# A change to a kernel

A Trainium2 kernel in raw Bass. Each change is traced through the code before it is run; then its result is given, and at the end why.

## The inputs

From the reference program:

~~~python
kernel_name = 'mk_decoder_preln_d2_seqx_r8_7d42bb'
~~~

The reference program's inputs, by name, type and shape:

~~~text
x: float32 [2, 512, 128]
ctx_1024: float32 [2, 77, 128]
L0_attn_Wq: float32 [128, 128]
L0_attn_bq: float32 [128]
L0_attn_Wk: float32 [128, 128]
L0_attn_bk: float32 [128]
L0_attn_Wv: float32 [128, 128]
L0_attn_bv: float32 [128]
L0_attn_Wo: float32 [128, 128]
L0_attn_bo: float32 [128]
L0_attn_sample_idx: int32 [256]
L0_xattn_Wq: float32 [128, 128]
L0_xattn_bq: float32 [128]
L0_xattn_Wk: float32 [128, 128]
L0_xattn_bk: float32 [128]
L0_xattn_Wv: float32 [128, 128]
L0_xattn_bv: float32 [128]
L0_xattn_Wo: float32 [128, 128]
L0_xattn_bo: float32 [128]
L0_ffn_router_weight: float32 [16, 128]
L0_ffn_e_bias: float32 [16]
L0_ffn_gate_w: float32 [16, 64, 128]
L0_ffn_up_w: float32 [16, 64, 128]
L0_ffn_down_w: float32 [16, 128, 64]
L0_ffn_sh_gate_w: float32 [128, 128]
L0_ffn_sh_up_w: float32 [128, 128]
L0_ffn_sh_down_w: float32 [128, 128]
L1_attn_w_r: float32 [128, 128]
L1_attn_w_k: float32 [128, 128]
L1_attn_w_v: float32 [128, 128]
L1_attn_w_g: float32 [128, 128]
L1_attn_w_o: float32 [128, 128]
L1_attn_time_maa_k: float32 [128]
L1_attn_time_maa_v: float32 [128]
L1_attn_time_maa_r: float32 [128]
L1_attn_time_maa_g: float32 [128]
L1_attn_time_decay: float32 [16]
L1_attn_time_faaaa: float32 [16]
L1_attn_ln_g: float32 [128]
L1_attn_ln_b: float32 [128]
L1_xattn_W_q: float32 [128, 128]
L1_xattn_b_q: float32 [128]
L1_xattn_W_k: float32 [128, 128]
L1_xattn_b_k: float32 [128]
L1_xattn_W_v: float32 [128, 128]
L1_xattn_b_v: float32 [128]
L1_xattn_W_o: float32 [128, 128]
L1_xattn_b_o: float32 [128]
L1_ffn_router_w: float32 [4, 128]
L1_ffn_rn_g: float32 [128]
L1_ffn_rn_b: float32 [128]
L1_ffn_w1: float32 [4, 128, 256]
L1_ffn_ln_g: float32 [4, 256]
L1_ffn_ln_b: float32 [4, 256]
L1_ffn_w2: float32 [4, 256, 128]
L1_ffn_on_g: float32 [128]
L1_ffn_on_b: float32 [128]
~~~

## The kernel

This version passes the check below. Parts that the changes do not touch are left out, as marked.

~~~python
from contextlib import ExitStack
import concourse.bass as bass
from concourse import mybir
ALU = mybir.AluOpType
ACT = mybir.ActivationFunctionType
AXX = mybir.AxisListType.X
F32 = mybir.dt.float32
BF16 = mybir.dt.bfloat16
F32R = mybir.dt.float32r
I32 = mybir.dt.int32
U32 = mybir.dt.uint32
P = 128
D = 128
B, S = 2, 512
T = B * S
NT = T // P
CB = S // P
H, HD = 16, 8
NS = 256
TOPK = 31
SLOTS = 32
G = H // 4
NC = 77
NCP = NC + 1
HK = H * NC
NB = -(-HK // P)
VW = D + H
CW = 103
KP = 3 * CW
E, EG = 16, 4
NM = 9
FE, FH = 4, 256
NEG = -3.0e38
STRUCK = 2 * NEG / 3
ASCALE = HD ** -0.5
COLS = ["a_bq", "a_bk", "x0_bq", "x0_bk", "x1_bq", "x1_bk", "maa_k", "maa_v", "maa_r", "maa_g",
        "td", "rn_g", "rn_b", "hn_g", "hn_b"]
COL = {n: i for i, n in enumerate(COLS)}
NCOL = len(COLS) + 16
ROWS = ["a_bv", "a_bo", "x0_bv", "x0_bo", "x1_bv", "x1_bo", "on_g", "on_b"]
ROW = {n: i for i, n in enumerate(ROWS)}
WA = ["a_q", "a_k", "a_v", "a_o"]
WB = ["x0_q", "x0_k", "x0_v", "x0_o", "x1_q", "x1_k", "x1_v", "x1_o"]
WR = ["w_r", "w_k", "w_v", "w_g", "w_o"]
def build(nc, x, sidx, consts, small, selx, bdx, cols, rows, wa, wb, ctxt, wm, rw, wr, tdrow, urow, w1, w2, rwf, ebias, out):
    with ExitStack() as ctx:
        def sb(name, shape, dt=F32):
            return ctx.enter_context(nc.sbuf_tensor(name, shape, dt))
        made = {}
        def s(name):
            if name not in made:
                made[name] = ctx.enter_context(nc.semaphore(name))
            return made[name]
        ps = ctx.enter_context(nc.psum_tensor("ps", [P, 8, 512], F32))
# ... lines 55 to 72 left out
        w1_sb = wm_sb[:, 0:FE * FH]
        w2_sb = wm_sb[:, FE * FH:FE * FH + 8 * P]
        rw_sb = sb("rw_sb", [P, E + FE])
        eb_sb = sb("eb_sb", [P, E])
# ... lines 77 to 81 left out
        def col(n):
            return colsb[:, COL[n]:COL[n] + 1]
        def row(n):
            return rowsb[:, ROW[n] * P:(ROW[n] + 1) * P]
        def w(n):
            for names, t in ((WA, wa_sb), (WB, wb_sb), (WR, wr_sb)):
                if n in names:
                    i = names.index(n)
                    return t[:, i * P:(i + 1) * P]
# ... lines 91 to 93 left out
        KT = sb("KT", [P, B, S])
# ... lines 95 to 98 left out
        QT = big[:, 7168:8192].rearrange("p (b n) -> p b n", b=B)
# ... lines 100 to 104 left out
        def sb2(name, shape):
            with nc.sbuf_tensor(name + "_f", shape, F32) as plain:
                pass
            return plain, sb(name, shape, F32R)
# ... lines 109 to 113 left out
        QH, QL, KH, KL = range(4)
# ... lines 115 to 130 left out
        lamc = sb("lamc", [P, 4])
        def xchunk(c, src):
            return src[:, c // CB, (c % CB) * P:(c % CB + 1) * P]
        def xnchunk(c):
            return xnT[:, c // CB, 1 + (c % CB) * P:1 + (c % CB + 1) * P]
# ... lines 136 to 138 left out
        PRE_ORDER = [(l, kind) for l in range(2) for kind in ("k", 0, 1)]
        KEYS_AT, PRE_AT, QROWS_AT = (1, 9, 17), (2, 6, 10, 14, 18, 22), (26, 29)
# ... lines 141 to 143 left out
        OH = bd[:, :].rearrange("p (c n) -> p c n", c=NT)
        OHT = big[:, 4096:8192].rearrange("p (c n) -> p c n", c=NT)
# ... lines 146 to 156 left out
        MT = attnT[0:32, :, :]
# ... lines 158 to 173 left out
        NPT = 12
        PTx = [aux[:, i * S:(i + 1) * S] for i in range(8)] + [big[:, 4096 + i * S:4096 + (i + 1) * S] for i in range(4)]
        rsx = big[:, 6144:6656]
        NAT_BANK = ((0, 2, 6, 0, 2, 6, 0, 2), (6, 4, 6, 4, 6, 4, 6, 4))
        MAX_BANK = (4, 7)
        MASK_PARTS = ((0, 0, 0, 103, 0), (1, 0, 103, 128, 0), (1, 25, 0, 78, 1), (2, 0, 78, 128, 1), (2, 50, 0, 53, 2))
        V_BANK, SUM_BANK, OUT_BANK = (4, 6), (5, 7), (5, 4)
# ... lines 181 to 193 left out
        GU_BANK = ((0, 2), (1, 3), (6, 7))
        W_BANK = (1, 3, 0, 2)
# ... lines 196 to 202 left out
        GT = aux[:, 2048:3072].rearrange("p (b n) -> p b n", b=B)
# ... lines 204 to 216 left out
        hn = [hn[0][:, c, :] for c in range(CB)] + [hn[1 + c // 2][:, c % 2, :] for c in range(CB)]
        hidT = big[:, 4096:8192].rearrange("p (k n) -> p k n", k=8)
        otm = aux[:, 1024:2048].rearrange("p (c n) -> p c n", c=NT)
        HB = (0, 2, 6)
        fsm = sb("fsm", [P, NT, FE])
        fw = sb("fw", [P, NT, FE])
        f1 = sb("f1", [P, NT])
        f2 = sb("f2", [P, NT])
# ... lines 225 to 232 left out
        def _(sp):
            for b in range(B):
                sp.dma_start(x_tm[:, b * CB:(b + 1) * CB, :], x_v[:, b * CB:(b + 1) * CB, :]).then_inc(s(f"x_in{b}"), 16)
                if b == 0:
                    sp.dma_start(cst[:, :], consts).then_inc(s("in_first"), 16)
                    sp.dma_start(sidx_i, sidx).then_inc(s("in_first"), 16)
                    sp.dma_start(sm[:, :], small).then_inc(s("in_first"), 16)
            sp.dma_start(wa_sb[:, :], wa).then_inc(s("in_attn"), 16)
            sp.dma_start(colsb[:, :], cols).then_inc(s("in_attn"), 16)
            sp.dma_start(rowsb[:, :], rows).then_inc(s("in_attn"), 16)
            sp.dma_start(ctxT[:, :, :], ctxt).then_inc(s("in_ctx"), 16)
            sp.dma_start(wb_sb[:, :], wb).then_inc(s("in_ctx"), 16)
            for c, r0, p0, p1, n in MASK_PARTS:
                sp.dma_start(headsum[r0:r0 + p1 - p0, c, :], bdx[p0:p1, n, 0:32]).then_inc(s("in_ctx"), 16)
            sp.dma_start(tdr[:, :], tdrow).then_inc(s("in_ctx"), 16)
            sp.dma_start(ur[:, :], urow).then_inc(s("in_ctx"), 16)
            sp.dma_start(rw_sb[:, 0:E], rw).then_inc(s("in_moe"), 16)
            sp.dma_start(eb_sb[:, :], ebias).then_inc(s("in_moe"), 16)
            sp.dma_start(wm_sb[:, :], wm).then_inc(s("in_moe"), 16)
            sp.dma_start(wr_sb[:, :], wr).then_inc(s("in_last"), 16)
            sp.dma_start(rw_sb[:, E:E + FE], rwf).then_inc(s("in_last"), 16)
            sp.wait_ge(s("x_up"), NT)
            sp.dma_start(sel_sb, selx).then_inc(s("in_sel"), 16)
            for b in range(B):
                sp.wait_ge(s(f"dn_ps{b}"), NM)
            sp.dma_start(w1_sb, w1).then_inc(s("in_late"), 16)
            sp.dma_start(w2_sb, w2).then_inc(s("in_late"), 16)
            for b in range(B):
                sp.wait_ge(s("final"), b + 1)
                sp.dma_start(out_v[:, b * CB:(b + 1) * CB, :], otm[:, b * CB:(b + 1) * CB, :]).then_inc(s("stored"), 16)
            sp.wait_ge(s("stored"), 16 * B)
        def wait_x(eng, k, c):
            if k == 0:
                eng.wait_ge(s(f"x_in{c // CB}"), 16)
            else:
                eng.wait_ge(s("x_up"), NT * (k - 1) + c + 1)
        @block.tensor
        def _(pe):
            mm, tr = nc.tensor.matmul, nc.tensor.transpose
            def keep_warm(n, bank):
                for _ in range(n):
                    mm(ps[:, bank, :], const16[:, 0:P], const16[:, 0:512], start=True, stop=True)
            def turn_batch(k, b, bank):
                for j in range(CB):
                    pe.wait_ge(s("xn"), NT * k + CB * b + j + 1)
                    i = tr(ps[:, bank, j * P:(j + 1) * P], xn_tm[:, CB * b + j, :], ident)
                i.then_inc(s("xnT_ps"), 1)
            def ln_transpose(k, sem="xn", out_sem="xnT_ps", bank=6):
                for b in range(B):
                    for j in range(CB):
                        pe.wait_ge(s(sem), NT * k + CB * b + j + 1)
                        i = tr(ps[:, bank + b, j * P:(j + 1) * P], xn_tm[:, CB * b + j, :], ident)
                    i.then_inc(s(out_sem), 1)
            pe.wait_ge(s("filled"), 1)
            keep_warm(24, 0)
            pe.wait_ge(s("in_first"), 16 * 3)
            ln_transpose(0)
# ... lines 290 to 308 left out
            def pre_groups():
                for i, (l, kind) in enumerate(PRE_ORDER):
                    if i:
                        pe.wait_ge(s("pre"), i)
                    if kind == "k":
                        r = mm(ps[:, 6, 0:B * NCP], w(f"x{l}_k"), ctxT[:, :, :].rearrange("p b n -> p (b n)"),
                               start=True, stop=True)
                    else:
                        pe.wait_ge(s("ctxrep"), 1)
                        for c in range(3):
# ... lines 319 to 323 left out
            def a_pack(m):
                b, g = m // G, m % G
                mm(ps[:, 6, :], sel4[:, QH, g * P:(g + 1) * P], Qh[:, b, :], start=True, stop=False)
                mm(ps[:, 6, :], sel4[:, QL, g * P:(g + 1) * P], Ql[:, b, :], start=False, stop=True).then_inc(s("a_pk_ps"), 1)
            def q_rows(b):
                for j in range(CB):
                    i = mm(ps[:, 6, j * P:(j + 1) * P], xnchunk(CB * b + j), w("a_q"), start=True, stop=True)
                i.then_inc(s("a_qt_ps"), 1)
            def a_keys(m):
                b, gg = m // 2, m % 2
                if m:
                    pe.wait_ge(s("a_bd"), 2 * m)
                for g in (2 * gg, 2 * gg + 1):
                    o = ps[:, 7, (g % 2) * NS:(g % 2 + 1) * NS]
                    mm(o, sel4[:, KH, g * P:(g + 1) * P], Ksh[:, b, :], start=True, stop=False)
                    i = mm(o, sel4[:, KL, g * P:(g + 1) * P], Ksl[:, b, :], start=False, stop=True)
                i.then_inc(s("a_kp_ps"), 1)
# ... lines 341 to 348 left out
            for n in range(B * G * CB):
# ... lines 350 to 375 left out
                elif n in QROWS_AT:
                    b = QROWS_AT.index(n)
                    if b == 0:
                        pe.wait_ge(s("a_qp"), B * G)
                        pe.wait_ge(s("pre"), 6)
                    else:
                        pe.wait_ge(s("a_qtl"), b)
                    q_rows(b)
# ... lines 384 to 410 left out
            NG = B * G
            for n in range(NG + 3):
                if n < NG:
                    b, g = n // G, n % G
                    pe.wait_ge(s("qbd"), b + 1)
                    pe.wait_ge(s("a_exp"), n - 1) if n >= 2 else pe.wait_ge(s("oh"), B)
                    mm(ps[:, n % 2, :], Qbd[:, b, 4 * g:4 * g + 4, :].rearrange("p h n -> p (h n)"), KT[:, b, :],
                       start=True, stop=True).then_inc(s("ag_ps"), 1)
                m = n - 1
                if 0 <= m < NG:
                    b, g = m // G, m % G
                    pe.wait_ge(s("a_exp"), m + 1)
                    pe.wait_ge(s("pta"), m - 1) if m >= 2 else pe.wait_ge(s("qbd"), B)
                    for c in range(CB):
                        i = tr(ps[:, 2 + m % 2, c * P:(c + 1) * P], Pa[:, m % 2, c * P:(c + 1) * P], ident)
                    i.then_inc(s("pta_ps"), 1)
                m = n - 2
                if 0 <= m < NG:
                    b, g = m // G, m % G
                    pe.wait_ge(s("pta"), m + 1)
                    pe.wait_ge(s("dg"), m - 1) if m >= 2 else pe.wait_ge(s("qbd"), B)
                    for c in range(CB):
                        i = mm(ps[:, 4 + m % 2, 0:32], PTa[:, m % 2, c * P:(c + 1) * P],
# ... lines 434 to 448 left out
            def context(l, k):
                L = f"x{l}"
                keep_warm(8, 2)
                ln_transpose(k)
                keep_warm(3, 2)
                for b in range(B):
                    pe.wait_ge(s("xnT"), 2 * k + b + 1)
# ... lines 456 to 459 left out
                def natural(b, r):
# ... lines 461 to 469 left out
                    elif r == 1:
                        pe.wait_ge(s("x_mneg"), 2 * l + 1)
                    else:
                        pe.wait_ge(s("x_mx"), done + r - 1)
                    for v in range(2):
# ... lines 475 to 477 left out
                def max_transpose(b, j):
                    pe.wait_ge(s("x_mx"), 16 * l + (2 * j + 2 if b == 0 else 16))
                    i = tr(ps[:, MAX_BANK[b], j * P:(j + 1) * P], mxp[:, b, j, :], ident)
                    if j == CB - 1:
                        i.then_inc(s("x_mt_ps"), 1)
                def scores(b, c, g):
                    n, rows, cols = 12 * b + 4 * c + g, slice(32 * g, 32 * g + 32), slice(c * CW, (c + 1) * CW)
                    if n < 4:
                        pe.wait_ge(s("x_mx"), 16 * l + 8)
                    else:
                        pe.wait_ge(s("x_exp"), 24 * l + n - 3)
                    if c == 0 and g == 0:
                        pe.wait_ge(s("x_mneg"), 2 * l + b + 1)
                    mm(ps[0:CW, g, :], Kbd[rows, l, b, cols], QTx[rows, b, :], start=True, stop=False)
                    mm(ps[0:CW, g, :], indT[rows, cols], mneg[rows, b, :], start=False, stop=True).then_inc(s("x_st_ps"), 1)
# ... lines 493 to 507 left out
                def output_half(b, h):
                    pe.wait_ge(s("x_at"), 4 * l + 2 * b + (2 if b == 0 else h + 1))
                    for j in (2 * h, 2 * h + 1):
                        i = mm(ps[:, OUT_BANK[b], j * P:(j + 1) * P], attnT[:, b, j * P:(j + 1) * P], w(f"{L}_o"),
                               start=True, stop=True)
                    i.then_inc(s("x_op_ps"), 1)
# ... lines 514 to 543 left out
            def moe_pair(n):
                return n % 2 if n < 5 else (2, 1, 0)[(n - 5) % 3]
            def gate_up(n):
                b, i = n // NM, n % NM
                g, u = GU_BANK[moe_pair(n)]
                pe.wait_ge(s("xnT"), 2 * 2 + b + 1 if n < 5 else 2 * 2 + 2)
                if n >= 6:
                    pe.wait_ge(s("m_h1"), n - 2)
                elif n in (2, 3, 4):
                    pe.wait_ge(s("m_h1"), n - 1)
                mm(ps[:, g, :], wm_sb[:, i * P:(i + 1) * P], xnT[:, b, 1:S + 1], start=True,
                   stop=True).then_inc(s("g_ps"), 1)
                mm(ps[:, u, :], wm_sb[:, (NM + i) * P:(NM + i + 1) * P], xnT[:, b, 1:S + 1], start=True,
                   stop=True).then_inc(s("u_ps"), 1)
            def expand(m):
                q, v, b = m % 4, m // 4 % 2, m // 8
                pe.wait_ge(s("combT"), b + 1)
                if m < 4:
                    pe.wait_ge(s("m_h1"), 16 + m // 2)
                else:
                    pe.wait_ge(s("m_h2"), m - 3)
                rows = slice(32 * q, 32 * q + E)
                mm(ps[:, W_BANK[q], :], pairsel[rows, v * P:(v + 1) * P], combT[rows, b, :], start=True,
                   stop=True).then_inc(s("w_ps"), 1)
            def down(b, i):
                n = NM * b + i
                if i < NM - 1:
                    pe.wait_ge(s("m_h2"), b * (NM - 1) + i + 1)
                else:
                    pe.wait_ge(s("m_h1"), NM * B)
                for c in range(CB):
                    r = mm(ps[:, 6 + b, c * P:(c + 1) * P], hs[n][:, c * P:(c + 1) * P],
                           wm_sb[:, (2 * NM + i) * P:(2 * NM + i + 1) * P], start=(i == NM - 1 and c == 0),
                           stop=(i == NM - 2), skip_group_check=True)
                r.then_inc(s(f"dn_ps{b}"), 1)
            keep_warm(6, 2)
            output_half(1, 0)
            turn_batch(2, 0, 3)
# ... lines 582 to 621 left out
            for i in range(3, 8):
                down(1, i)
            keep_warm(8, 4)
            pe.wait_ge(s("x_up"), 3 * NT)
            ln_transpose(3)
            keep_warm(3, 4)
            pe.wait_ge(s("in_last"), 16 * 2)
            def r_project_r(b):
                pe.wait_ge(s("mix"), 4 * b + 2)
                if b:
                    pe.wait_ge(s("rbd"), 2)
                    pe.wait_ge(s("r_kv"), 1)
                mm(ps[:, 4, :], w("w_r"), mixes[:, 2, b, :], start=True, stop=True).then_inc(s("r_pj_ps"), 1)
            def r_project_k(b):
                pe.wait_ge(s("mix"), 4 * b + 3)
                if b:
                    pe.wait_ge(s("r_kv"), 2)
                mm(ps[:, (5, 7)[b], :], w("w_k"), mixes[:, 0, b, :], start=True, stop=True).then_inc(s("r_pj_ps"), 1)
            def r_project_rows(b):
                if b:
                    pe.wait_ge(s("rbd"), 4)
                    pe.wait_ge(s("r_kv"), 3)
                else:
                    pe.wait_ge(s("xnT"), 8)
                for j in range(CB):
# ... lines 647 to 654 left out
            def r_project_g(b):
                pe.wait_ge(s("mix_g"), b + 1)
                if b:
                    pe.wait_ge(s("r_g"), 1)
                else:
                    pe.wait_ge(s("r_kv"), 4)
                mm(ps[:, 4, :], w("w_g"), mixes[:, 3, b, :], start=True, stop=True).then_inc(s("r_gp_ps"), 1)
            def r_scores(c):
                b, ts = c // CB, slice((c % CB) * P, (c % CB + 1) * P)
                pe.wait_ge(s("rbd"), 2 * b + (c % CB) // 2 + 1)
                pe.wait_ge(s("r_kt"), b + 1)
                for q in range(4):
                    rows = slice(32 * q, 32 * q + 32)
                    if c >= 1:
                        pe.wait_ge(s("r_p"), 4 * (c - 1) + q + 1)
                    mm(ps[:, q, :], KTr[rows, b, ts], Rbd[rows, b, :, ts], start=True, stop=True).then_inc(s("r_s_ps"), 1)
            def r_state(c):
                if c % CB < CB - 1:
                    pe.wait_ge(s("r_kv"), 2 * (c // CB) + 2)
                    pe.wait_ge(s("r_vt"), c // CB + 1)
                    if c >= 1:
                        pe.wait_ge(s("um"), c - c // CB)
                    mm(ps[:, 5, 0:P], Ktm[:, c, :], V_tm[:, c, :], start=True, stop=True).then_inc(s("u_st_ps"), 1)
# ... lines 678 to 692 left out
            def r_mean(b):
                pe.wait_ge(s("r_y"), b + 1)
                mm(ps[:, 6 + b, :], bdiag, yc[:, b, :], start=True, stop=True).then_inc(s("r_mean_ps"), 1)
            def r_variance(b):
                pe.wait_ge(s("r_sq"), b + 1)
                for j in range(CB):
                    i = mm(ps[:, 6 + b, j * H:(j + 1) * H], sq[:, b, j * P:(j + 1) * P], hmask, start=True, stop=True)
                i.then_inc(s("r_var_ps"), 1)
            def r_spread(b):
                pe.wait_ge(s("r_rs"), b + 1)
                for j in range(CB):
                    i = mm(ps[:, 6 + b, j * P:(j + 1) * P], gx[b][:, j * P:(j + 1) * P],
                           ident, start=True, stop=True)
                i.then_inc(s("r_sp_ps"), 1)
            def r_output(b):
                pe.wait_ge(s("r_yg"), b + 1)
                pe.wait_ge(s("r_g"), B)
                pe.wait_ge(s("um"), B * (CB - 1))
                for c in range(CB * b, CB * b + CB):
                    i = mm(ps[:, 4 + b, (c % CB) * P:(c % CB + 1) * P], xchunk(c, yc), w("w_o"), start=True, stop=True)
                i.then_inc(s("r_op_ps"), 1)
            r_project_r(0)
            r_project_k(0)
            r_project_rows(0)
            for c in range(NT + 1):
                if c < NT:
                    r_scores(c)
                if c == 0:
                    r_project_r(1)
                    r_project_k(1)
                if c >= 1:
                    r_out(c - 1)
                if c == 1:
                    r_project_rows(1)
                if c in (2, 3):
                    r_project_g(c - 2)
                if c < NT:
                    r_state(c)
                if c == CB + 1:
                    r_mean(0)
                if c == CB + 2:
                    r_variance(0)
            r_spread(0)
            r_mean(1)
            r_variance(1)
            r_output(0)
            r_spread(1)
            r_output(1)
            output_half = context(1, 4)
            def f_hidden(c):
                pe.wait_ge(s("xnT"), 2 * 5 + c // CB + 1)
                if c >= 3:
                    pe.wait_ge(s("f_hn"), 3 * (c - 2))
                    pe.wait_ge(s("f_hv"), c - 2)
                for v in range(2):
                    i = mm(ps[:, HB[c % 3] + v, :], xnchunk(c), w1_sb[:, v * 512:(v + 1) * 512], start=True, stop=True)
                i.then_inc(s("f_h_ps"), 1)
            def f_turn(b, qs):
                pe.wait_ge(s("f_hn"), 3 * CB * (b + 1))
                pe.wait_ge(s("f_hv"), CB * (b + 1))
                for q in qs:
                    r = 8 * b + q
                    if r == 0:
                        pe.wait_ge(s("fsub"), 1)
                    if r >= 2:
                        pe.wait_ge(s("f_hT"), r - 1)
                    for j in range(CB):
                        i = tr(ps[:, 4 + r % 2, j * P:(j + 1) * P], hn[CB * b + j][:, q * P:(q + 1) * P], ident)
                    i.then_inc(s("f_hT_ps"), 1)
            def f_down(b):
                pe.wait_ge(s("f_hT"), 8 * (b + 1))
                for j in range(CB):
                    c = CB * b + j
                    if c == 0:
                        pe.wait_ge(s("f_hn"), 3 * 6)
                        pe.wait_ge(s("f_hv"), 6)
                    if c >= 2:
                        pe.wait_ge(s("f_cmb"), c - 1)
                    for e in range(FE):
                        for v in range(2):
                            i = mm(ps[:, 6 + c % 2, e * P:(e + 1) * P], hidT[:, 2 * e + v, j * P:(j + 1) * P],
                                   w2_sb[:, (2 * e + v) * P:(2 * e + v + 1) * P], start=(v == 0), stop=(v == 1))
                    i.then_inc(s("f_o_ps"), 1)
            keep_warm(6, 2)
            output_half(1, 0)
            turn_batch(5, 0, 3)
            pe.wait_ge(s("in_late"), 16 * 2)
            f_hidden(0)
            output_half(1, 1)
            f_hidden(1)
            f_hidden(2)
            turn_batch(5, 1, 5)
            f_hidden(3)
            pe.wait_ge(s("rwgb"), 2)
            pe.wait_ge(s("xnT"), 2 * 5 + 2)
            for c in range(NT):
                mm(ps[:, 4, c * FE:(c + 1) * FE], xnchunk(c), rwgb[:, 0:FE], start=True, stop=True)
            mm(ps[:, 4, NT * FE:(NT + 1) * FE], ones, rwgb[:, FE:2 * FE], start=True, stop=True).then_inc(s("fl_ps"), 1)
            f_hidden(4)
            f_turn(0, range(2))
            f_hidden(5)
            f_turn(0, range(2, 4))
            f_hidden(6)
            f_turn(0, range(4, 6))
            f_hidden(7)
            f_turn(0, range(6, 8))
            f_down(0)
            f_turn(1, range(8))
            f_down(1)
        @block.scalar
        def _(act):
            A = nc.scalar.activation
            def copy_batch(k, b, bank):
                act.wait_ge(s("xnT_ps"), 2 * k + b + 1)
                A(xnT[:, b, 1:S + 1], ps[:, bank, :], ACT.Copy).then_inc(s("xnT"), 1)
            def ln_copy(k):
                for b in range(B):
                    if k == 0 and b == 0:
                        act.wait_ge(s("filled"), 2)
                    act.wait_ge(s("xnT_ps"), 2 * k + b + 1)
                    A(xnT[:, b, 1:S + 1], ps[:, 6 + b, :], ACT.Copy).then_inc(s("xnT"), 1)
            ln_copy(0)
            for b in range(B):
                act.wait_ge(s("xsamp_ps"), b + 1)
                A(xsamp[:, b, :], ps[:, b, 0:NS], ACT.Copy).then_inc(s("xsamp"), 1)
            act.wait_ge(s("in_attn"), 16 * 3)
            for b in range(B):
                act.wait_ge(s("ks_ps"), b + 1)
                A(KsT[:, b, :], ps[:, 2 + b, 0:NS], ACT.Identity, bias=col("a_bk")).then_inc(s("ks"), 1)
            for b in range(B):
                act.wait_ge(s("ks"), b + 1)
                A(Ksh[:, b, :], KsT[:, b, :], ACT.Copy).then_inc(s("ksh"), 1)
            for b in range(B):
                act.wait_ge(s("a_q_ps"), b + 1)
                A(QT[:, b, :], ps[:, 4 + b, :], ACT.Identity, bias=col("a_bq")).then_inc(s("a_q"), 1)
                act.wait_ge(s("a_q"), b + 1)
                A(Qh[:, b, :], QT[:, b, :], ACT.Copy).then_inc(s("a_qh"), 1)
            act.wait_ge(s("in_first"), 16 * 3)
            def key_blocks(m):
                act.wait_ge(s("a_kp_ps"), m + 1)
                for v in range(2):
                    u = 2 * m + v
                    if u >= 4:
                        act.wait_ge(s("as_ps"), CB * (u - 3))
                    for j in range(4):
                        i = A(bda[:, u % 4, j, :], ps[:, 7, v * NS:(v + 1) * NS], ACT.Copy, scale=quad[:, j:j + 1])
                    i.then_inc(s("a_bd"), 1)
            def query_rows(m):
                act.wait_ge(s("a_pk_ps"), m + 1)
                A(Qp[:, m % G, (m // G) * S:(m // G + 1) * S], ps[:, 6, :], ACT.Copy).then_inc(s("a_qp"), 1)
            key_blocks(0)
            query_rows(0)
            for b in range(B):
                act.wait_ge(s("a_k_ps"), b + 1)
                A(KT[:, b, :], ps[:, b, :], ACT.Identity, bias=col("a_bk")).then_inc(s("a_k"), 1)
            def pre_copies():
                for i, (l, kind) in enumerate(PRE_ORDER):
                    act.wait_ge(s("pre_ps"), i + 1)
                    if kind == "k":
                        act.wait_ge(s("bkm"), 2)
                        src = ps[:, 6, 0:B * NCP].rearrange("p (b n) -> p b n", b=B)[:, :, 0:NC]
                        for j in range(4):
                            r = A(Kbd[:, l, :, j * NC:(j + 1) * NC], src, ACT.Identity, scale=gm[:, j:j + 1], bias=bkm[:, l, j:j + 1])
                    else:
                        r = A(Vst[0:CW, l, kind, :, :], ps[0:CW, 6, 0:3 * P].rearrange("p (c n) -> p c n", c=3), ACT.Copy)
                    r.then_inc(s("pre"), 1)
                    yield
            pre = pre_copies()
            for n in range(B * G * CB):
                m = n // CB
                if n % 4 == 0 and m + 1 < B * G:
                    query_rows(m + 1)
                elif n in KEYS_AT:
                    key_blocks(1 + KEYS_AT.index(n))
                elif n in PRE_AT:
                    next(pre)
                elif n in QROWS_AT:
                    b = QROWS_AT.index(n)
                    act.wait_ge(s("a_qt_ps"), b + 1)
# ... lines 872 to 905 left out
            def context(l, k):
                L = f"x{l}"
# ... lines 908 to 911 left out
                def negative_max(b):
                    act.wait_ge(s("x_mt_ps"), 2 * l + b + 1)
                    A(mneg[:, b, :], ps[:, MAX_BANK[b], :], ACT.Copy, scale=-1.0).then_inc(s("x_mneg"), 1)
# ... lines 915 to 930 left out
            def silu(n):
                act.wait_ge(s("g_ps"), n + 1)
                g = GU_BANK[n % 2 if n < 5 else (2, 1, 0)[(n - 5) % 3]][0]
                A(hs[n], ps[:, g, :], ACT.Silu).then_inc(s("m_silu"), 1)
            copy_batch(2, 0, 3)
# ... lines 936 to 949 left out
            def r_blocks(b, h):
                ts = slice(h * 256, (h + 1) * 256)
                act.wait_ge(s("r_pj_ps"), 4 * b + 1)
                for j in range(4):
                    i = A(Rbd[:, b, j, ts], ps[:, 4, ts], ACT.Copy, scale=gm[:, j:j + 1])
                i.then_inc(s("rbd"), 1)
            def r_keys(b):
                act.wait_ge(s("r_pj_ps"), 4 * b + 2)
                A(KTr[:, b, :], ps[:, (5, 7)[b], :], ACT.Copy).then_inc(s("r_kt"), 1)
            def r_values(b):
                act.wait_ge(s("r_pj_ps"), 4 * b + 4)
                A(V_tm[:, CB * b:CB * b + CB, :], ps[:, (6, 7)[b], :].rearrange("p (c d) -> p c d", c=CB),
                  ACT.Copy).then_inc(s("r_vt"), 1)
            def r_gates(b):
                act.wait_ge(s("r_gp_ps"), b + 1)
                A(GT[:, b, :], ps[:, 4, :], ACT.Silu).then_inc(s("r_g"), 1)
            def r_sum(b):
                act.wait_ge(s("y_ps"), 4 * CB * (b + 1))
                A(yc[:, b, :], ps[:, 6 + b, :], ACT.Copy).then_inc(s("r_y"), 1)
            def r_deviation(b):
                act.wait_ge(s("r_var"), b + 1)
                A(gn[:, b, :], gv[:, b, :], ACT.Sqrt).then_inc(s("r_sd"), 1)
# ... lines 972 to 992 left out
            def f_norm(c):
                act.wait_ge(s("f_st"), c + 1)
                for e in range(FE - 1):
                    if e == 2:
                        act.wait_ge(s("f_hv"), c + 1)
                    A(hn[c][:, e * FH:(e + 1) * FH], ps[:, HB[c % 3] + e // 2, (e % 2) * FH:(e % 2 + 1) * FH],
                      ACT.Identity, scale=frs[:, c, e:e + 1], bias=fnm[:, c, e:e + 1]).then_inc(s("f_hn"), 1)
            def f_relu(b, q):
                act.wait_ge(s("f_hT_ps"), 8 * b + q + 1)
                if b == 1 and q == 0:
                    act.wait_ge(s("f_o_ps"), CB)
                A(hidT[:, q, :], ps[:, 4 + (8 * b + q) % 2, :], ACT.Relu, scale=colsb[:, len(COLS) + q:len(COLS) + q + 1],
                  bias=colsb[:, len(COLS) + 8 + q:len(COLS) + 9 + q]).then_inc(s("f_hT"), 1)
            f_norm(0)
            f_norm(1)
# ... lines 1008 to 1018 left out
        def _(dve):
            V = nc.vector
            chain = [0]
            def link(ins):
                chain[0] += 1
                ins.then_inc(s("dve_chain"), 1)
                dve.wait_ge(s("dve_chain"), chain[0])
            def ln_stats(k, b):
                cs = range(CB * b, CB * b + CB)
                for c in cs:
                    wait_x(dve, k, c)
                    i = V.bn_stats(st[:, c, :], x_tm[:, c, :])
                link(i)
                for c in cs:
                    i = V.bn_aggr(mv[:, c, :], st[:, c, :])
                link(i)
                V.tensor_scalar(veps[:, CB * b:CB * b + CB], mv[:, CB * b:CB * b + CB, 1], 1e-5, None,
                                ALU.add).then_inc(s("veps"), 1)
            def ln_norm(k, b):
                dve.wait_ge(s("rstd"), 2 * k + b + 1)
                for c in range(CB * b, CB * b + CB):
                    V.tensor_scalar(xn_tm[:, c, :], x_tm[:, c, :], mv[:, c, 0:1], rstd[:, c:c + 1],
                                    ALU.subtract, ALU.mult).then_inc(s("xn"), 1)
            def add_residual(bank, b, sem, ops):
                dve.wait_ge(s(ops), b + 1)
                cs = slice(CB * b, CB * b + CB)
                V.tensor_tensor(x_tm[:, cs, :], ps[:, bank, :].rearrange("p (c d) -> p c d", c=CB), x_tm[:, cs, :],
                                ALU.add).then_inc(s(sem), CB)
# ... lines 1047 to 1092 left out
            for r in range(4):
# ... lines 1094 to 1097 left out
                if r == 3:
                    link(i)
                else:
                    link(V.match_replace(nxt, v, cur, NEG))
            link(V.tensor_copy(idxf[:, :], idx[:, :]))
# ... lines 1103 to 1115 left out
            def place(n):
                V.tensor_scalar(OHT[:, n, :], iota_row, idxcol[:, n:n + 1], None, ALU.is_equal).then_inc(s("oht"), 1)
# ... lines 1118 to 1147 left out
            def context(l, xbk, after):
                def take_max(b, r):
                    j, u = r // 2, r % 2
                    bank = NAT_BANK[b][r]
                    dve.wait_ge(s("x_s_ps"), 2 * (16 * l + 8 * b + r + 1))
                    V.tensor_reduce(mxp[:, b, j, 64 * u:64 * u + 64:HD].rearrange("p (v h) -> p v h", v=2),
                                    ps[:, bank:bank + 2, 0:4 * NC].rearrange("p v (h n) -> p v h n", n=NC),
                                    AXX, ALU.max).then_inc(s("x_mx"), 1)
                def normalise(b, halves):
                    dve.wait_ge(s("x_sum"), 24 * l + 12 * b + 12)
                    for h in halves:
                        half_of = slice(h * 256, h * 256 + 256)
                        src, r = ps[:, SUM_BANK[b], half_of], rsx[:, half_of]
                        if l == 0:
                            link(V.tensor_scalar(r, src, 1e-9, None, ALU.add))
                            src = r
                        link(V.reciprocal(r, src))
                        if h == 0:
                            dve.wait_ge(s("x_pv"), 24 * l + 12 * b + 12)
                        V.tensor_tensor(attnT[:, b, half_of], ps[:, V_BANK[b], half_of], r, ALU.mult).then_inc(s("x_at"), 1)
                def add_output(b):
                    dve.wait_ge(s("x_op_ps"), 4 * l + 2 * b + 2)
                    dve.wait_ge(s("xb"), xbk + b + 1)
                    cs = slice(CB * b, CB * b + CB)
                    V.tensor_tensor(x_tm[:, cs, :], ps[:, OUT_BANK[b], :].rearrange("p (c d) -> p c d", c=CB), x_tm[:, cs, :],
                                    ALU.add).then_inc(s("x_up"), CB)
# ... lines 1174 to 1184 left out
            def product(n):
                u = GU_BANK[n % 2 if n < 5 else (2, 1, 0)[(n - 5) % 3]][1]
                dve.wait_ge(s("m_silu"), n + 1)
                dve.wait_ge(s("u_ps"), n + 1)
                V.tensor_tensor(hs[n], hs[n], ps[:, u, :], ALU.mult).then_inc(s("m_h1"), 1)
# ... lines 1190 to 1205 left out
            def r4(i):
                return rt[:, :, 4 * i:4 * i + 4]
# ... lines 1208 to 1218 left out
            def rank_of(vals, cnt, dst, before, t1, t2):
                me = vals.unsqueeze(3).broadcast_to([P, NT, cnt, cnt])
                other = vals.unsqueeze(2).broadcast_to([P, NT, cnt, cnt])
                bm = before.unsqueeze(1).broadcast_to([P, NT, cnt, cnt])
                V.tensor_tensor(t1, other, me, ALU.is_gt)
                link(V.tensor_tensor(t2, other, me, ALU.is_equal))
                link(V.tensor_tensor(t2, t2, bm, ALU.mult))
                link(V.tensor_tensor(t1, t1, t2, ALU.add))
                link(V.reduce_sum(dst, t1, AXX))
# ... lines 1228 to 1257 left out
            def add_bonus(h):
                V.scalar_tensor_tensor(out=Wtab[:, h, :], in0=ident, scalar=ur[:, h:h + 1], in1=Wtab[:, h, :],
                                       op0=ALU.mult, op1=ALU.add)
# ... lines 1261 to 1281 left out
            def r_decay_queries(b):
                dve.wait_ge(s("rbd"), 2 * b + 2)
                V.tensor_tensor(Rw[:, b, :].rearrange("p (c t) -> p c t", c=CB), ps[:, 4, :].rearrange("p (c t) -> p c t", c=CB),
                                rpow[:, :].unsqueeze(1).broadcast_to([P, CB, P]), ALU.mult).then_inc(s("r_kv"), 1)
            def r_decay_keys(b):
                dve.wait_ge(s("r_pj_ps"), 4 * b + 3)
                V.tensor_tensor(Ktm[:, CB * b:CB * b + CB, :], ps[:, (7, 4)[b], :].rearrange("p (c d) -> p c d", c=CB),
                                kpow[:, :].unsqueeze(1).broadcast_to([P, CB, D]), ALU.mult).then_inc(s("r_kv"), 1)
# ... lines 1290 to 1292 left out
            def r_centre(b):
                dve.wait_ge(s("r_mean_ps"), b + 1)
                V.scalar_tensor_tensor(out=yc[:, b, :], in0=ps[:, 6 + b, :], scalar=-1.0 / HD, in1=yc[:, b, :],
                                       op0=ALU.mult, op1=ALU.add).then_inc(s("r_yc"), 1)
                dve.wait_ge(s("r_yc"), b + 1)
                V.tensor_tensor(sq[:, b, :], yc[:, b, :], yc[:, b, :], ALU.mult).then_inc(s("r_sq"), 1)
            def r_variance(b):
                dve.wait_ge(s("r_var_ps"), b + 1)
                V.tensor_scalar(gv[:, b, :], ps[:, 6 + b, 0:CB * H], 1.0 / HD, 64e-5, ALU.mult, ALU.add).then_inc(s("r_var"), 1)
            def r_scale(b):
                r, t = gy[:, b, :], gn[:, b, :]
                dve.wait_ge(s("r_sd"), b + 1)
                link(V.reciprocal(r, t))
                link(V.tensor_tensor(t, r, gv[:, b, :], ALU.mult))
                link(V.scalar_tensor_tensor(out=t, in0=t, scalar=-0.5, in1=r, op0=ALU.mult, op1=ALU.mult))
                wide = [P, CB * H, HD]
                V.scalar_tensor_tensor(out=gx[b].rearrange("p (g d) -> p g d", d=HD), in0=t.unsqueeze(2).broadcast_to(wide),
                                       scalar=1.5, in1=r.unsqueeze(2).broadcast_to(wide), op0=ALU.add,
                                       op1=ALU.mult).then_inc(s("r_rs"), 1)
            def r_gate(b):
                y = yc[:, b, :]
                dve.wait_ge(s("r_sp_ps"), b + 1)
                link(V.tensor_tensor(y, y, ps[:, 6 + b, :], ALU.mult))
                link(V.tensor_scalar(y, y, col("hn_g"), col("hn_b"), ALU.mult, ALU.add))
                V.tensor_tensor(y, y, GT[:, b, :], ALU.mult).then_inc(s("r_yg"), 1)
            for m in range(NT):
# ... lines 1319 to 1325 left out
                if j < CB - 1:
# ... lines 1327 to 1334 left out
                    if j == 0:
                        V.tensor_copy(St[:, k % 2, :], Um[:, :]).then_inc(s("state"), 1)
                    else:
                        dve.wait_ge(s("state"), k)
                        V.scalar_tensor_tensor(out=St[:, k % 2, :], in0=St[:, (k - 1) % 2, :], scalar=w128, in1=Um[:, :],
# ... lines 1340 to 1353 left out
            def add_recurrence(b):
                dve.wait_ge(s("r_op_ps"), b + 1)
                cs = slice(CB * b, CB * b + CB)
                V.tensor_tensor(x_tm[:, cs, :], ps[:, 4 + b, :].rearrange("p (c d) -> p c d", c=CB), x_tm[:, cs, :],
                                ALU.add).then_inc(s("x_up"), CB)
# ... lines 1359 to 1368 left out
            def f_stats(c):
                dve.wait_ge(s("f_h_ps"), c + 1)
                for e in range(FE):
                    i = V.bn_stats(fst[:, e, :], ps[:, HB[c % 3] + e // 2, (e % 2) * FH:(e % 2 + 1) * FH])
                link(i)
                for e in range(FE):
                    i = V.bn_aggr(fmv[:, c, e, :], fst[:, e, :])
                link(i)
                V.tensor_scalar(fve[:, c, :], fmv[:, c, :, 1], 1e-5, None, ALU.add).then_inc(s("f_ve"), 1)
            def f_shift(c):
                dve.wait_ge(s("f_rs"), c + 1)
                V.scalar_tensor_tensor(out=fnm[:, c, :], in0=fmv[:, c, :, 0], scalar=-1.0, in1=frs[:, c, :],
                                       op0=ALU.mult, op1=ALU.mult).then_inc(s("f_st"), 1)
                e = FE - 1
                V.tensor_scalar(hn[c][:, e * FH:(e + 1) * FH], ps[:, HB[c % 3] + 1, FH:2 * FH], fmv[:, c, e, 0:1],
                                frs[:, c, e:e + 1], ALU.subtract, ALU.mult).then_inc(s("f_hv"), 1)
            def f_combine(c):
                dve.wait_ge(s("f_o_ps"), c + 1)
                bank = ps[:, 6 + c % 2, :]
                link(V.tensor_scalar(otm[:, c, :], bank[:, 0:P], fw[:, c, 0:1], None, ALU.mult))
                for e in range(1, FE):
                    i = V.scalar_tensor_tensor(out=otm[:, c, :], in0=bank[:, e * P:(e + 1) * P], scalar=fw[:, c, e:e + 1],
                                               in1=otm[:, c, :], op0=ALU.mult, op1=ALU.add)
                    if e < FE - 1:
                        link(i)
                i.then_inc(s("f_cmb"), 1)
            f_stats(0)
            ln_norm(5, 1)
            f_stats(1)
            f_shift(0)
            link(V.tensor_tensor(f2[:, :], rstd[:, :], rstd[:, :], ALU.mult))
            link(V.tensor_tensor(f2[:, :], f2[:, :], mv[:, :, 1], ALU.mult))
            V.tensor_scalar(f2[:, :], f2[:, :], 1e-5, None, ALU.add).then_inc(s("f_v2"), 1)
            f_stats(2)
            f_shift(1)
            f_shift(2)
            dve.wait_ge(s("fl_ps"), 1)
            dve.wait_ge(s("f_r2"), 1)
            raw = ps[:, 4, 0:NT * FE].rearrange("p (c e) -> p c e", e=FE)
            link(V.tensor_tensor(lg[:, :, :], raw, f2[:, :].unsqueeze(2).broadcast_to([P, NT, FE]), ALU.mult))
            link(V.tensor_tensor(lg[:, :, :], lg[:, :, :], ps[:, 4, NT * FE:(NT + 1) * FE].unsqueeze(1).broadcast_to([P, NT, FE]),
                                 ALU.add))
            link(V.tensor_reduce(f1[:, :], lg[:, :, :], AXX, ALU.max))
            V.tensor_tensor(fsm[:, :, :], lg[:, :, :], f1[:, :].unsqueeze(2).broadcast_to([P, NT, FE]),
                            ALU.subtract).then_inc(s("fsub"), 1)
            f_stats(3)
            f_shift(3)
            f_stats(4)
            dve.wait_ge(s("fexp"), 1)
            link(V.reduce_sum(f1[:, :], fsm[:, :, :], AXX))
            link(V.reciprocal(f1[:, :], f1[:, :]))
            link(V.tensor_tensor(fsm[:, :, :], fsm[:, :, :], f1[:, :].unsqueeze(2).broadcast_to([P, NT, FE]), ALU.mult))
            f_shift(4)
            rank_of(fsm[:, :, :], FE, fw[:, :, :], before4, c1, c2)
            f_stats(5)
            link(V.tensor_scalar(fw[:, :, :], fw[:, :, :], 1.5, None, ALU.is_lt))
            link(V.tensor_tensor(fw[:, :, :], fw[:, :, :], fsm[:, :, :], ALU.mult))
            link(V.reduce_sum(f1[:, :], fw[:, :, :], AXX))
            link(V.tensor_scalar(f1[:, :], f1[:, :], 1e-8, None, ALU.add))
            f_shift(5)
            link(V.reciprocal(f1[:, :], f1[:, :]))
            link(V.tensor_tensor(fw[:, :, :], fw[:, :, :], f1[:, :].unsqueeze(2).broadcast_to([P, NT, FE]), ALU.mult))
            f_stats(6)
            f_shift(6)
            f_stats(7)
            f_shift(7)
            def last_layernorm(b):
                cs = range(CB * b, CB * b + CB)
                sl = slice(CB * b, CB * b + CB)
                dve.wait_ge(s("f_cmb"), CB * (b + 1))
                for c in cs:
                    i = V.bn_stats(st[:, c, :], otm[:, c, :])
                link(i)
                for c in cs:
                    i = V.bn_aggr(mv[:, c, :], st[:, c, :])
                link(i)
                V.tensor_scalar(veps[:, sl], mv[:, sl, 1], 1e-5, None, ALU.add).then_inc(s("veps"), 1)
                dve.wait_ge(s("rstd"), 2 * 6 + b + 1)
                for c in cs:
                    i = V.tensor_scalar(otm[:, c, :], otm[:, c, :], mv[:, c, 0:1], rstd[:, c:c + 1], ALU.subtract, ALU.mult)
                link(i)
                link(V.tensor_tensor(otm[:, sl, :], otm[:, sl, :], row("on_g").unsqueeze(1).broadcast_to([P, CB, D]), ALU.mult))
                dve.wait_ge(s("xb"), 6 + b + 1)
                V.tensor_tensor(otm[:, sl, :], otm[:, sl, :], x_tm[:, sl, :], ALU.add).then_inc(s("final"), 1)
            for b in range(B):
                for j in range(CB):
                    f_combine(CB * b + j)
                last_layernorm(b)
        @block.gpsimd
        def _(pool):
            Gp = nc.gpsimd
            def inv_std(k):
                for b in range(B):
                    pool.wait_ge(s("veps"), 2 * k + b + 1)
                    sl = slice(CB * b, CB * b + CB)
                    Gp.tensor_tensor(rstd[:, sl], veps[:, sl], half[:, 0:CB], ALU.pow).then_inc(s("rstd"), 1)
            def with_bias(k, name):
                for b in range(B):
                    pool.wait_ge(s("xn"), NT * k + CB * (b + 1))
                    sl = slice(CB * b, CB * b + CB)
                    Gp.tensor_tensor(x_tm[:, sl, :], x_tm[:, sl, :], row(name).unsqueeze(1).broadcast_to([P, CB, D]),
                                     ALU.add).then_inc(s("xb"), 1)
            def repeat_context():
                for b in range(B):
                    Gp.tensor_copy(ctx4[:, b, 0:4 * NC].rearrange("p (h n) -> p h n", h=4),
                                   ctxT[:, b, 0:NC].unsqueeze(1).broadcast_to([P, 4, NC]))
                Gp.memset(ctx4[:, :, 4 * NC:KP], 0.0).then_inc(s("ctxrep"), 1)
            def prepare_blocks():
                Gp.memset(mxp[:, :, :, :], 0.0)
                Gp.memset(indT[:, 4 * NC:KP].bitcast(F32), 0.0)
                Gp.memset(Kbd[:, :, :, 4 * NC:KP], 0.0).then_inc(s("x_init"), 1)
            def value_blocks(l):
                for b in range(B):
                    pool.wait_ge(s("pre"), 3 * l + 2 + b)
                    v = Vst[0:CW, l, b, :, :]
                    Gp.tensor_tensor(v, v, row(f"x{l}_bv")[0:CW].unsqueeze(1).broadcast_to([CW, 3, P]), ALU.add).then_inc(s("vb"), 1)
                    pool.wait_ge(s("vb"), 2 * l + b + 1)
                    v = v.rearrange("p c (g n) -> p c g n", g=G)
                    Gp.tensor_tensor(v, v, headsum[0:CW, :, :].unsqueeze(2).broadcast_to([CW, 3, G, 32]), ALU.mult).then_inc(s("vbdx"), 1)
            Gp.memset(half[:, :], -0.5).then_inc(s("filled"), 1)
            Gp.memset(xnT[:, :, 0:1], 0.0).then_inc(s("filled"), 1)
            Gp.memset(sel4[:, :, :].bitcast(F32), 0.0).then_inc(s("filled"), 1)
            pool.wait_ge(s("filled"), 1)
            inv_std(0)
            pool.wait_ge(s("in_first"), 16 * 3)
            pool.wait_ge(s("filled"), 3)
            for t, where in terms.items():
                i = Gp.tensor_copy(sel4[:, t, :].rearrange("p (h t d) -> p h t d", t=4, d=HD)[:, :, where, :],
                                   ident.rearrange("p (h d) -> p h d", d=HD).unsqueeze(2).broadcast_to([P, H, 2, HD]))
            i = Gp.tensor_copy(ones_r[:, :], ones[0:32, :])
            i.then_inc(s("sel"), 1)
            pool.wait_ge(s("in_ctx"), 16 * 9)
            repeat_context()
            prepare_blocks()
            pool.wait_ge(s("in_attn"), 16 * 3)
            pool.wait_ge(s("lam"), 2)
            Gp.tensor_scalar(lamr[:, :], lamr[:, :], 3.0e38, None, ALU.min).then_inc(s("lam_ok"), 1)
            Gp.tensor_scalar(lamc[:, 0:1], lamc[:, 0:1], 3.0e38, None, ALU.min).then_inc(s("lam_ok"), 1)
            pool.wait_ge(s("lam_ok"), 2)
            Gp.tensor_scalar(lamc[:, 1:2], lamc[:, 0:1], -1.0, None, ALU.mult).then_inc(s("lam_ok"), 2)
            Gp.tensor_tensor(Wtab[:, :, :], gapT.unsqueeze(1).broadcast_to([P, H, P]),
                             lamr[:, ::HD].unsqueeze(2).broadcast_to([P, H, P]), ALU.mult).then_inc(s("gap"), 1)
            with_bias(0, "a_bo")
            value_blocks(0)
            value_blocks(1)
            Gp.memset(Vx[:, :, :, :], 0.0).then_inc(s("filled"), 1)
            pool.wait_ge(s("wexp"), 1)
            Gp.tensor_tensor(Wtab[:, :, :], Wtab[:, :, :], causal.unsqueeze(1).broadcast_to([P, H, P]),
                             ALU.mult).then_inc(s("wmask"), 1)
            inv_std(1)
            pool.wait_ge(s("x_mx"), 2)
            with_bias(1, "x0_bo")
            Gp.memset(comb[:, :, :, E:32], 0.0).then_inc(s("filled"), 1)
            inv_std(2)
            inv_std(3)
            pool.wait_ge(s("filled"), 5)
            def mix_gate(b):
                pool.wait_ge(s("mix"), 4 * (b + 1))
                pool.wait_ge(s("r_kv"), 2)
                Gp.tensor_tensor(mixes[:, 3, b, :], xx[:, b, :], col("maa_g").broadcast_to([P, S]), ALU.mult).then_inc(s("mix_gx"), 1)
                pool.wait_ge(s("mix_gx"), b + 1)
                Gp.tensor_tensor(mixes[:, 3, b, :], mixes[:, 3, b, :], xnT[:, b, 1:S + 1], ALU.add).then_inc(s("mix_g"), 1)
# ... lines 1531 to 1551 left out
def kernel(**inputs):
# ... lines 1553 to 1559 left out
    def every(v):
        return np.broadcast_to(v, (P,) + v.shape)
    def side(parts):
        return np.concatenate(parts, axis=1)
# ... lines 1564 to 1609 left out
    for n, v in given.items():
        arrays[f"{n}_dram"] = np.ascontiguousarray(v)
        args.append(nc.dram_tensor(f"{n}_dram", v.shape, mybir.dt.from_np(v.dtype), kind="ExternalInput").ap())
    args.append(nc.dram_tensor("out_dram", (B, S, D), F32, kind="ExternalOutput").ap())
# ... lines 1614 to 1616 left out
~~~

## The check

Each version is built for the chip and then run in the instruction-level simulator with its race detector on. The run must end, and the outputs must be finite and agree with the reference within bounds. A version can fail by a data race, a semaphore race, a deadlock, NaN or inf, wrong values, a read of memory that it has not written, or a refusal by the build. The simulator fills memory that was never written with NaN and refuses most reads of bytes that still belong to an earlier tile.

## Change 1, to the kernel above

~~~diff
--- before.py
+++ after.py
@@ -773,6 +773,13 @@
                             i = mm(ps[:, 6 + c % 2, e * P:(e + 1) * P], hidT[:, 2 * e + v, j * P:(j + 1) * P],
                                    w2_sb[:, (2 * e + v) * P:(2 * e + v + 1) * P], start=(v == 0), stop=(v == 1))
                     i.then_inc(s("f_o_ps"), 1)
+            def f_expert(e):
+                pe.wait_ge(s("f_hT"), 8 + 2 * e + 2)
+                for j in range(CB):
+                    for v in range(2):
+                        i = mm(ps[:, e, j * P:(j + 1) * P], hidT[:, 2 * e + v, j * P:(j + 1) * P],
+                               w2_sb[:, (2 * e + v) * P:(2 * e + v + 1) * P], start=(v == 0), stop=(v == 1))
+                i.then_inc(s("f_oe_ps"), 1)
             keep_warm(6, 2)
             output_half(1, 0)
             turn_batch(5, 0, 3)
@@ -782,12 +789,14 @@
             f_hidden(1)
             f_hidden(2)
             turn_batch(5, 1, 5)
-            f_hidden(3)
             pe.wait_ge(s("rwgb"), 2)
             pe.wait_ge(s("xnT"), 2 * 5 + 2)
             for c in range(NT):
                 mm(ps[:, 4, c * FE:(c + 1) * FE], xnchunk(c), rwgb[:, 0:FE], start=True, stop=True)
             mm(ps[:, 4, NT * FE:(NT + 1) * FE], ones, rwgb[:, FE:2 * FE], start=True, stop=True).then_inc(s("fl_ps"), 1)
+            keep_warm(4, 5)
+            f_hidden(3)
+            keep_warm(6, 5)
             f_hidden(4)
             f_turn(0, range(2))
             f_hidden(5)
@@ -797,8 +806,13 @@
             f_hidden(7)
             f_turn(0, range(6, 8))
             f_down(0)
-            f_turn(1, range(8))
-            f_down(1)
+            f_turn(1, range(4))
+            f_expert(0)
+            f_turn(1, range(4, 6))
+            f_expert(1)
+            f_turn(1, range(6, 8))
+            f_expert(2)
+            f_expert(3)
         @block.scalar
         def _(act):
             A = nc.scalar.activation
@@ -1450,10 +1464,25 @@
                 link(V.tensor_tensor(otm[:, sl, :], otm[:, sl, :], row("on_g").unsqueeze(1).broadcast_to([P, CB, D]), ALU.mult))
                 dve.wait_ge(s("xb"), 6 + b + 1)
                 V.tensor_tensor(otm[:, sl, :], otm[:, sl, :], x_tm[:, sl, :], ALU.add).then_inc(s("final"), 1)
-            for b in range(B):
+            def combine_expert(e):
+                dve.wait_ge(s("f_oe_ps"), e + 1)
                 for j in range(CB):
-                    f_combine(CB * b + j)
-                last_layernorm(b)
+                    c, src = CB + j, ps[:, e, j * P:(j + 1) * P]
+                    if e == 0:
+                        i = V.tensor_scalar(otm[:, c, :], src, fw[:, c, 0:1], None, ALU.mult)
+                    else:
+                        i = V.scalar_tensor_tensor(out=otm[:, c, :], in0=src, scalar=fw[:, c, e:e + 1], in1=otm[:, c, :],
+                                                   op0=ALU.mult, op1=ALU.add)
+                if e < FE - 1:
+                    link(i)
+                else:
+                    i.then_inc(s("f_cmb"), CB)
+            for j in range(CB):
+                f_combine(j)
+            last_layernorm(0)
+            for e in range(FE):
+                combine_expert(e)
+            last_layernorm(1)
         @block.gpsimd
         def _(pool):
             Gp = nc.gpsimd
~~~

### Trace

1. The hunks in order.
 - PE gains `f_expert(e)`: it waits on `f_hT`, reads `hidT[:, 2e..2e+1]` and `w2_sb`, writes bank e (0 to 3), and increments the new semaphore `f_oe_ps`.
 - `f_hidden(3)` moves behind the router matmuls (bank 4), between `keep_warm(4, 5)` and `keep_warm(6, 5)`, both on bank 5.
 - `f_turn(1, range(8))` and `f_down(1)` become turns split as 4, 2, 2, interleaved with four `f_expert` calls.
 - DVE: the loop over b is unrolled. Batch 0 is unchanged; batch 1 uses `combine_expert(e)`, which reads bank e and `fw`, writes `otm[:, 4..7]`, and uses `dve_chain` and then `f_cmb` += 4.

2. Do the warming matmuls on bank 5 overwrite data still to be read? `turn_batch(5, 1, 5)` puts the transposes there, and ACT copies them to `xnT`. In the new order `pe.wait_ge(s("xnT"), 2 * 5 + 2)` comes before the router matmuls, and both calls follow. Each copy adds one to `xnT`, so 12 means that the twelfth copy, k=5 b=1, has read its bank. The next user of bank 5 is `f_turn` with r=1, a PE write queued later, and its reader waits on `f_hT_ps`. The Trainium skill's PSUM page forbids two engines in one bank and quadrant at once; no other engine has an access to bank 5 open here. `const16` is already read by `keep_warm(6, 2)` in this section. Its definition is left out, so a later overwrite cannot be tested; none shows in the printed lines.

3. Can moving `f_hidden(3)` close a cycle? The router needs `rwgb` 2 and `xnT` 12. DVE runs f_stats(0), ln_norm(5,1), f_stats(1), f_shift(0), f_stats(2), f_shift(1), f_shift(2), then waits on `fl_ps`. Those need `f_h_ps` up to 3, which `f_hidden(0..2)` supply, all before the router. The first DVE need of `f_h_ps` 4 is `f_stats(3)`, behind `fl_ps` in both versions. ACT's `f_norm(3)` needs `f_st` 4, from `f_shift(3)`, so it also lay behind the router before. `f_hidden(3)` itself waits for `f_hn` 3 and `f_hv` 1, both independent of it. No cycle arises.

4. Banks of the moved call: c=3 gives HB[0]=0, so banks 0 and 1. The waits `3*(c-2)=3` and `c-2=1` cover the readers of c=0. `f_stats(0)` reads these banks earlier on DVE, and its last one is linked before `f_shift(0)`. The later position adds no reader.

5. Does `f_expert` find banks 0 to 3 free? Hidden chunks c=6 use banks 0 and 1, and c=7 uses 2 and 3. The ACT readers add 3 to `f_hn` per chunk and DVE adds one to `f_hv`. `f_turn(1, range(4))` opens with waits for `f_hn` 3·4·2=24 and `f_hv` 8, so every reader through c=7 is done. `f_expert(0)` stands after it in PE's program. Meanwhile DVE reads 6 and 7 in `f_combine(0..3)`, and ACT reads 4 and 5. All are different banks. After `f_expert(e)` nobody writes bank e again, so `combine_expert(e)` needs no return wait.

6. Is the `f_hT` threshold right? Batch 0 leaves 8. `f_relu(1, q)` brings it to 9+q. Expert e reads q=2e and 2e+1, so it needs 10+2e: e=0 wants 10, e=1 12, e=2 14, e=3 16. The code says `8 + 2 * e + 2`, the same values. Turns issued before each are q<4, q<6, q<8, q<8, so the transposes needed for 10, 12, 14 and 16 already precede the wait. Inside the turns r=8 waits for 7, r=11 for 10 and r=15 for 14, each reachable.

7. `hidT` overwrite: `f_relu(1, 0)` waits for `f_o_ps` 4. `f_down(0)` makes one increment for each of four chunks, reaching exactly 4, and ends its reads of `hidT`. The remaining relus follow on ACT. With `f_down(1)` gone the total stays at 4; every printed wait on it wants at most 4 (`f_combine(3)` wants c+1=4). `f_down(0)` waits for `f_cmb` 1 and 2, which f_combine(0) and (1) supply.

8. Accumulation in one bank: for j=0..3 the pair v=0, v=1 runs start then stop before the next j. A start clears the bits of the whole bank on its quadrants, but data stays and the earlier j groups are closed. So columns j·128 to j·128+127 each hold the sum of two. Four groups of 128 fp32 fill 2 KiB exactly.

9. DVE chain. `combine_expert(0)` writes `otm[:, 4..7]` with four instructions, of which only the last increments `dve_chain`. Does e=1, j=0 then read a finished `otm[:, 4]`? The skill's tensor engine page calls the VectorE queue strict FIFO, and the wait is on the last of the four; the vector page says a next op does not start until the pipe is empty, and that a semaphore removes the stale read. Waiting for the fourth therefore covers the first. The same holds for e=1 to 2 and 2 to 3. At e=3 the last adds CB=4 to `f_cmb`: 4+4=8, what `last_layernorm(1)` waits for. Indices: c=4+j, source `ps[:, e, j*128..]`, weight `fw[:, c, e]`, as in `f_combine`. The source is the single PSUM input with an SBUF accumulator, which is legal.

10. `otm[:, 4..7]` is now written while `f_turn(1)` may still transpose q=4..7. Does it share bytes with `hn[4..7]`? `otm` is aux 1024:2048, so these chunks are aux 1536:2048. The tiles of `hn` are in lines left out, where chunks 4 to 7 lie in two tiles of 2048 columns. The passing code already writes `otm[:, 0..3]` while the batch 1 turns run. An overlap only of the upper half of `otm` cannot be shown from the printed lines. The output DMA for batch 0 reads only `otm[:, 0:4]`, which is disjoint.

11. Deadlock at the end: DVE does batch 0 with its layer norm, then waits on `f_oe_ps` 1 to 4. `f_expert` itself waits only on ACT's `f_hT`, and ACT waits on PE; the `f_hv` 8 of the turns between and the `f_cmb` 1 and 2 of `f_down(0)` come from DVE before it waits on `f_oe_ps`. No loop returns through DVE. `f_oe_ps` has one producer and ascending waits.

12. Every deadline closes on the printed lines. The riskiest new access is `f_expert(0)` into bank 0, closed by the `f_hn` 24 and `f_hv` 8 waits in `f_turn(1, range(4))`; next is `keep_warm(4, 5)`, closed by `xnT` 12. The residue is the unseen placement of `hn` and the left-out definition of `const16`. The forecast is a pass.

Verdict before the run: it passes the check (chance of passing: 88 in 100).

### Result

The version passed the check. It also gave the right result on a Trainium2 chip.

## Why change 1 passed

A near version failed with a data race:

~~~text
PsumBankConflict: PSUM bank conflict (core 0): DVE READ(ps) and the earlier PE WRITE(ps) both use PSUM bank 0, partitions 0-31, and nothing orders them: the earlier instruction is PE instruction #1176 and engine DVE is only synchronized with PE instructions through #1166.
Prior Instruction I-1907 :  PE Matmult out=[dt.float32@ps_set+128:[[4096, 128], [1, 128]]] in=[dt.float32@wm_sb_set+1408:[[3456, 128], [1, 128]], dt.float32@big_set+5632:[[8192, 128], [1, 128]]] start_tensor_calc=False stop_tensor_calc=True tile_size=(128, 128) tile_position=(0, 0) 
[cut]
~~~

From that version to this one:

~~~diff
--- before.py
+++ after.py
@@ -778,5 +778,5 @@
                 for j in range(CB):
                     for v in range(2):
-                        i = mm(ps[:, j, e * P:(e + 1) * P], hidT[:, 2 * e + v, j * P:(j + 1) * P],
+                        i = mm(ps[:, e, j * P:(j + 1) * P], hidT[:, 2 * e + v, j * P:(j + 1) * P],
                                w2_sb[:, (2 * e + v) * P:(2 * e + v + 1) * P], start=(v == 0), stop=(v == 1))
                 i.then_inc(s("f_oe_ps"), 1)
@@ -1468,5 +1468,5 @@
                 dve.wait_ge(s("f_oe_ps"), e + 1)
                 for j in range(CB):
-                    c, src = CB + j, ps[:, j, e * P:(e + 1) * P]
+                    c, src = CB + j, ps[:, e, j * P:(j + 1) * P]
                     if e == 0:
                         i = V.tensor_scalar(otm[:, c, :], src, fw[:, c, 0:1], None, ALU.mult)
~~~

The easiest break is PE starting the next expert while DVE still reads the last one. `f_expert(e)` waits only on `f_hT`; nothing makes it wait for `combine_expert(e - 1)`. What keeps that safe is `mm(ps[:, e, j * P:(j + 1) * P], ...)`: each expert has its own bank, read through the same index after `f_oe_ps`.

The near version wrote `ps[:, j, e * P:(e + 1) * P]`, so every expert touched banks 0 to 3. The message's write has output `ps_set+128`, which is bank 0, column 128, so e=1, j=0. Its operand `big_set+5632` is `hidT` base 4096 plus 3·512, so q=3 and v=1. DVE was synchronized through PE #1166. Eight transposes and the v=0 matmul fit between that and #1176, so #1166 is likely the last matmul of `f_expert(0)` and the read likely belongs to `combine_expert(0)`. Columns were disjoint, but the bank was shared.

The deciding rule is the PSUM page's and the message's: two engines must be ordered by bank and quadrant, not by address. The banks' earlier readers are covered by `f_hn` 24 and `f_hv` 8 at the head of `f_turn(1, range(4))`. The near version on a chip is not run.

The trace in hindsight. The forecast was right. Step 5 decided it: banks 0 to 3 are free after `f_hn` 24 and `f_hv` 8, and no bank is written again after its expert, so no return wait is needed. That is exactly what the near version broke. Step 12 ranked the first write to bank 0 as riskiest, rather than the overlap of one expert's write with the previous expert's read. Steps 2 and 10 rested on left-out lines: the definition of `const16` and the placement of the `hn` tiles under `otm[:, 4..7]`. The clean run with the race detector settles both doubts for the simulator, and the chip run gave the right result.

To carry over. When a final stage is split so that one engine reads part e while PE computes part e+1 with no return wait, check that the parts differ in PSUM bank, since disjoint columns of one bank still conflict.
